# A change to a kernel

A Trainium2 kernel in raw Bass. Each change is traced through the code before it is run; then its result is given, and at the end why.

## The inputs

From the reference program:

~~~python
kernel_name = 'mk_decoder_preln_d2_seqx_r4_004f61'
~~~

The reference program's inputs, by name, type and shape:

~~~text
x: float32 [32, 100, 256]
ctx_768: float32 [32, 361, 192]
mask_BxS2_bk0: bool [32, 361]
mask_1x1xSxS2_bk0: bool [1, 1, 100, 361]
L0_attn_w_qkv: float32 [256, 768]
L0_attn_w_proj: float32 [256, 256]
L0_xattn_ln_x_g: float32 [192]
L0_xattn_ln_x_b: float32 [192]
L0_xattn_ln_l_g: float32 [256]
L0_xattn_ln_l_b: float32 [256]
L0_xattn_qn_g: float32 [64]
L0_xattn_kn_g: float32 [64]
L0_xattn_Wq: float32 [256, 256]
L0_xattn_Wkv: float32 [512, 192]
L0_xattn_Wlkv: float32 [512, 256]
L0_xattn_Wo: float32 [256, 256]
L0_xattn_bo: float32 [256]
L0_ffn_in_proj_w: float32 [768, 256]
L0_ffn_in_proj_b: float32 [768]
L0_ffn_out_proj_w: float32 [256, 256]
L0_ffn_out_proj_b: float32 [256]
L0_ffn_gate_w: float32 [8, 256]
L0_ffn_gate_b: float32 [8]
L0_ffn_expert_w: float32 [8, 256, 256]
L0_ffn_expert_b: float32 [8, 256]
L0_ffn_ln1_w: float32 [256]
L0_ffn_ln1_b: float32 [256]
L0_ffn_ln2_w: float32 [256]
L0_ffn_ln2_b: float32 [256]
L1_attn_wq: float32 [256, 256]
L1_attn_bq: float32 [256]
L1_attn_wk: float32 [256, 256]
L1_attn_bk: float32 [256]
L1_attn_wv: float32 [256, 256]
L1_attn_bv: float32 [256]
L1_attn_wo: float32 [256, 256]
L1_attn_bo: float32 [256]
L1_attn_w1: float32 [16, 256]
L1_attn_b1: float32 [256]
L1_attn_w2: float32 [256, 16]
L1_attn_b2: float32 [16]
L1_attn_hadamard: float32 [8, 8]
L1_attn_rot: float32 [16, 8, 3]
L1_xattn_ln_gamma: float32 [256]
L1_xattn_ln_beta: float32 [256]
L1_xattn_Wq: float32 [256, 1024]
L1_xattn_Wkv: float32 [192, 2048]
L1_xattn_Wo: float32 [1024, 256]
L1_xattn_bo: float32 [256]
L1_ffn_shared_w1: float32 [1024, 256]
L1_ffn_shared_w2: float32 [256, 1024]
L1_ffn_experts_w1: float32 [8, 1024, 256]
L1_ffn_experts_w2: float32 [8, 256, 1024]
L1_ffn_gate_w: float32 [8, 256]
~~~

## The kernel

This version passes the check below. Parts that the changes do not touch are left out, as marked.

~~~python
from contextlib import ExitStack
import numpy as np
import concourse.bass as bass
from concourse import mybir
ALU = mybir.AluOpType
ACT = mybir.ActivationFunctionType
AX = mybir.AxisListType
F32 = mybir.dt.float32
BF16 = mybir.dt.bfloat16
U8 = mybir.dt.uint8
I32 = mybir.dt.int32
B, S, D = 32, 100, 256
# ... lines 13 to 17 left out
RG = P // ROWS
XH, XD = 4, 64
WH, WD = 16, 64
WI = WH * WD
WM = WI // P
NE = 8
HID = 4 * D
HM = HID // P
LANES = 2
PAIRS = B // LANES
BANK = 512
BANKS = 8 // LANES
MASKED = -1e30
CTX_TILES = [(0, P), (P, P), (2 * P, CTX - 2 * P)]
NT = len(CTX_TILES)
CTX_CHUNKS = [(0, P), (P, CD - P)]
QT = NH // RG
class Fields(dict):
    def __getattr__(self, name):
        return self[name]
def head_at(r, e, c):
    return 2 * RG * c + 2 * r + e
def semaphores(nc, ctx, phase, names):
    return Fields(**{n: ctx.enter_context(nc.semaphore(f"{phase}_{n}")) for n in names.split()})
def buffers(nc, ctx, phase, **shapes):
    return Fields(**{n: ctx.enter_context(nc.sbuf_tensor(f"{phase}_{n}", s, F32)) for n, s in shapes.items()})
def lanes_of(eng, pair):
    return [(lane, eng.snap(pair * LANES + lane), eng.snap(pair * LANES + lane + 1)) for lane in range(LANES)]
def norm_of(nc, ctx, name):
    m = buffers(nc, ctx, name, stats=[S, LANES, 6], meanvar=[S, LANES, 2], vareps=[S, LANES, 1], rstd=[S, LANES, 1], hold=[S, 1])
    m.done = semaphores(nc, ctx, name, "stats meanvar vareps rstd")
    return m
def norm_stats(nc, dve, m, lanes, rows):
    for lane, b, n in lanes:
        nc.vector.bn_stats(m.stats[:, lane, :], rows(lane, b)).then_inc(m.done.stats, 1)
    dve.wait_ge(m.done.stats, lanes[-1][2])
    nc.vector.memset(m.hold[:, :], 0.0)
    for lane, b, n in lanes:
        nc.vector.bn_aggr(m.meanvar[:, lane, :], m.stats[:, lane, :]).then_inc(m.done.meanvar, 1)
def norm_root(nc, pool, g, m, lane, n):
    pool.wait_ge(m.done.meanvar, n)
    nc.gpsimd.tensor_tensor(m.vareps[:, lane, :], m.meanvar[:, lane, 1:2], g.eps[0:S, :], ALU.add).then_inc(m.done.vareps, 1)
    pool.wait_ge(m.done.vareps, n)
    nc.gpsimd.tensor_tensor(m.rstd[:, lane, :], m.vareps[:, lane, :], g.neg_half[0:S, 0:1], ALU.pow).then_inc(m.done.rstd, 1)
def norm_apply(nc, dve, m, lane, n, out, rows, done):
    dve.wait_ge(m.done.rstd, n)
    nc.vector.tensor_scalar(out, rows, m.meanvar[:, lane, 0:1], m.rstd[:, lane, :], ALU.subtract, ALU.mult).then_inc(done, 1)
def turn(nc, g, out, rows, chunks):
    for c in range(chunks):
        last = nc.tensor.transpose(out[:, c * S:(c + 1) * S], rows[:, c * P:(c + 1) * P], g.ident[0:S, 0:S])
    return last
def causal_phase(nc, g, w, mixture):
    name = "mix" if mixture else "self"
    ROWS_AT, QK_AT = (2, 3) if mixture else (1, 2)
    TWO = 2 * D
    with ExitStack() as ctx:
        s = semaphores(nc, ctx, name, "ones y yT_ready yT qk_ready q k v_ready v heads_ready rowsum heads headsT_ready headsT proj_ready added")
        a = [semaphores(nc, ctx, f"{name}{r}", "scores_ready rowmax shifted probs turned_ready probsT") for r in range(RG)]
        t = buffers(nc, ctx, name, y=[S, LANES, D], yT=[P, 2 * DC, S], q=[P, LANES, DC, P // HD, S], k=[P, LANES, DC, S],
                    v=[S, LANES, NH, HD + 1], rowmax=[S, 2, QT], probs=[S, 2, QT * S], probsT=[S, 2, QT * S],
                    rowsum=[S, NH], heads=[S, D], headsT=[P, DC, S])
# ... lines 79 to 85 stand in the diff
                        gmax=[S, 1, 1], gexp=[S, 1, NE], gsum=[S, 1, 1], grec=[S, 1, 1], gates=[S, 1, NE], above=[S, 1, NE, NE],
                        equal=[S, 1, NE, NE], rank=[S, 1, NE], coef=[S, 1, NE], coefT=[NE, S], sum=[S, D])
            m2, m3 = norm_of(nc, ctx, name + "_ln1"), norm_of(nc, ctx, name + "_ln2")
        bank = lambda k: g.psum[:, k, :]
        scores = lambda r: g.psum[0:S, r % 2, 0:QT * S]
        turned, out_bank, make, side = bank(2), bank(3), bank(4), bank(7)
        heads_out = out_bank[0:S, 0:NH * (HD + 1)].rearrange("s (h d) -> s h d", d=HD + 1)
        chunks = lambda ps, k: ps[:, 0:k * S].rearrange("p (c s) -> p c s", s=S)
        by_head = lambda rows: rows.rearrange("s (j k) -> s j k", k=S)
        block = ctx.enter_context(nc.Block())
        def batches(eng, run):
            run(None, (0, 0, 1), (1, 1, 2))
            with eng.Fori(0, PAIRS - 1) as pair:
                some = [(k % LANES, eng.snap(pair * LANES + k) if k else eng.snap(pair * LANES), eng.snap(pair * LANES + (k + 1))) for k in range(LANES + 2)]
                for k in range(1, LANES + 1):
                    run(some[k - 1], some[k], some[k + 1])
            run((0, B - 2, B - 1), (1, B - 1, B), None)
        FIRST, LAST = (0, 0, 1), (1, B - 1, B)
        @block.sync
        def _(sp):
            if not mixture:
                for sem, dst, src in g.loads:
                    sp.dma_start(dst, src).then_inc(sem, 16)
        @block.gpsimd
        def _(pool):
            if not mixture:
                nc.gpsimd.memset(g.eps[:, :], 1e-5).then_inc(g.loaded.filled, 1)
                nc.gpsimd.memset(g.neg_half[:, :], -0.5).then_inc(g.loaded.filled, 1)
            pool.wait_ge(g.loaded.filled, 2)
            nc.gpsimd.memset(t.v[:, :, :, HD:HD + 1], 1.0).then_inc(s.ones, 1)
            if mixture:
                pool.wait_ge(g.loaded.mix, g.total.mix)
            def rope(batch):
                lane, b, n = batch
                pool.wait_ge(s.y, n)
                y2 = t.y[:, lane, :].rearrange("s (f two) -> s f two", two=2)
                b2 = u.rope_b[:, :].rearrange("s (f two) -> s f two", two=2)
                sin2 = w.sin[:, :].rearrange("s (f two) -> s f two", two=2)
                nc.gpsimd.tensor_tensor(u.rope_a[:, :], t.y[:, lane, :], w.cos[:, :], ALU.mult)
                nc.gpsimd.tensor_tensor(b2[:, :, 0], y2[:, :, 1], sin2[:, :, 0], ALU.mult)
                nc.gpsimd.tensor_tensor(b2[:, :, 1], y2[:, :, 0], sin2[:, :, 1], ALU.mult).then_inc(z.rope_parts, 1)
                pool.wait_ge(z.rope_parts, n)
                nc.gpsimd.tensor_tensor(u.rope[:, :], u.rope_a[:, :], u.rope_b[:, :], ALU.add).then_inc(z.rope, 1)
            def first_norm(batch):
                lane, b, n = batch
                pool.wait_ge(z.normed, n)
                nc.gpsimd.tensor_tensor(u.after[:, :], u.after[:, :], w.ln1_w[:, :], ALU.mult).then_inc(z.x1_scaled, 1)
                pool.wait_ge(z.x1_scaled, n)
                nc.gpsimd.tensor_tensor(u.x1[:, :], u.after[:, :], w.ln1_b[:, :], ALU.add).then_inc(z.x1, 1)
            def add_rows(batch):
                lane, b, n = batch
                norm_root(nc, pool, g, m3, lane, n)
                pool.wait_ge(z.out, n)
                nc.gpsimd.tensor_tensor(u.sum[:, :], u.sum[:, :], w.ln2_w[:, :], ALU.mult).then_inc(z.out_scaled, 1)
# ... lines 140 to 155 stand in the diff
            if mixture:
# ... lines 157 to 163 stand in the diff
            pe.wait_ge(g.loaded.first, g.total.first)
            pe.wait_ge(s.ones, 1)
            if mixture:
                pe.wait_ge(g.loaded.mix, g.total.mix)
            src = DC if mixture else 0
            def make_rows(batch):
                lane, b, n = batch
                pe.wait_ge(s.y, n)
                if b is not FIRST[1]:
                    pe.wait_ge(s.v, pe.snap(n - 1))
                last = turn(nc, g, make, t.y[:, lane, :], DC)
                if mixture:
                    pe.wait_ge(z.rope, n)
                    last = turn(nc, g, make[:, DC * S:], u.rope[:, :], DC)
                last.then_inc(s.yT_ready, 1)
            def make_qk(batch):
                lane, b, n = batch
                pe.wait_ge(s.yT, n)
                for m in range(2 * DC):
                    for c in range(DC):
                        last = nc.tensor.matmul(make[:, m * S:(m + 1) * S], w.qkv[:, c, m * P:(m + 1) * P], t.yT[:, src + c, :],
                                                start=(c == 0), stop=(c == DC - 1))
                last.then_inc(s.qk_ready, 1)
            def make_v(batch):
                lane, b, n = batch
                pe.wait_ge(s.k, n)
                for c in range(DC):
                    last = nc.tensor.matmul(make[0:S, 0:D], t.yT[:, c, :], w.qkv[:, c, 2 * D:3 * D], start=(c == 0), stop=(c == DC - 1))
                last.then_inc(s.v_ready, 1)
            def score(batch, r):
                lane, b, n = batch
                if r == 0:
                    pe.wait_ge(s.k, n)
                nc.tensor.matmul(scores(r), g.ident_b[0:S, 0:S], g.causal[:, :], start=True, stop=False)
                for e in range(2):
                    for c in range(DC):
                        at = (e * DC + c) * S
                        last = nc.tensor.matmul(scores(r)[:, at:at + S], t.q[:, lane, c, 2 * r + e, :], t.k[:, lane, c, :],
                                                start=False, stop=(e == 1 and c == DC - 1))
                last.then_inc(a[r].scores_ready, 1)
            def turn_probs(batch, r):
                lane, b, n = batch
                pe.wait_ge(a[r].probs, n)
                if r > 0:
                    pe.wait_ge(a[r - 1].probsT, n)
                for j in range(QT):
                    last = nc.tensor.transpose(turned[0:S, j * S:(j + 1) * S], t.probs[:, r % 2, j * S:(j + 1) * S], g.ident[0:S, 0:S])
                last.then_inc(a[r].turned_ready, 1)
            def by_v(before, batch, r):
                lane, b, n = batch
                pe.wait_ge(a[r].probsT, n)
                if r == 0:
                    pe.wait_ge(s.v, n)
                    if before:
                        pe.wait_ge(s.added, before[2])
                for e in range(2):
                    for c in range(DC):
                        h, at = head_at(r, e, c), (e * DC + c) * S
                        last = nc.tensor.matmul(heads_out[:, h, :], t.probsT[:, r % 2, at:at + S], t.v[:, lane, h, :], start=True, stop=True)
                if r == RG - 1:
                    last.then_inc(s.heads_ready, 1)
# ... lines 225 to 227 left out
            def gate(batch):
                pe.wait_ge(z.x1T, batch[2])
                for c in range(DC):
                    nc.tensor.matmul(side[0:S, 0:NE], u.x1T[:, c, :], w.gate[:, c, :], start=(c == 0), stop=False)
                nc.tensor.matmul(side[0:S, 0:NE], g.ones[0:1, 0:S], w.gate_b[:, :], start=False, stop=True).then_inc(z.gates_ready, 1)
            def experts(batch, k):
                if k >= 2:
                    pe.wait_ge(z.added[2 * k - 3], batch[2])
                for c in range(DC):
                    last = nc.tensor.matmul(bank(5 + k % 2)[0:S, :], u.x1T[:, c, :], w.expert[:, c, k * TWO:(k + 1) * TWO], start=(c == 0), stop=(c == DC - 1))
                last.then_inc(z.experts_ready[k], 1)
            def biases(batch):
                pe.wait_ge(z.coef, batch[2])
                nc.tensor.transpose(side[0:NE, 0:S], u.coef[:, 0, :], g.ident[0:S, 0:S]).then_inc(z.coefT_ready, 1)
                pe.wait_ge(z.coefT, batch[2])
                nc.tensor.matmul(side[0:S, 0:D], u.coefT[:, :], w.expert_b[:, :], start=True, stop=True).then_inc(z.bias_ready, 1)
            def run(before, batch, after):
                lane, b, n = batch
                mix = before if mixture else None
                for r in range(RG):
                    if r < RG - 1:
                        score(batch, r + 1)
                    if mix and r == 1:
                        turn_x1(mix)
                    if mix and r == 2:
                        gate(mix)
                    if after and r == ROWS_AT:
                        make_rows(after)
                    if after and r == QK_AT:
                        make_qk(after)
                    turn_probs(batch, r)
                    if r > 0:
                        by_v(before, batch, r - 1)
                if mix:
                    experts(mix, 0)
                if after and not mixture:
                    make_v(after)
                by_v(before, batch, RG - 1)
                if mix:
                    experts(mix, 1)
                if after and mixture:
                    make_v(after)
                if after:
                    score(after, 0)
                if mix:
                    biases(mix)
                pe.wait_ge(s.heads, n)
                turn(nc, g, turned, t.heads[:, :], DC).then_inc(s.headsT_ready, 1)
                if mix:
                    experts(mix, 2)
                pe.wait_ge(s.headsT, n)
                for c in range(DC):
                    last = nc.tensor.matmul(out_bank[0:S, 0:D], t.headsT[:, c, :], w.proj[:, c, :], start=(c == 0), stop=(not mixture and c == DC - 1))
                if mixture:
                    last = nc.tensor.matmul(out_bank[0:S, 0:D], g.ones[0:1, 0:S], w.proj_b[:, :], start=False, stop=True)
                last.then_inc(s.proj_ready, 1)
                if mix:
                    experts(mix, 3)
            make_rows(FIRST)
            make_qk(FIRST)
            make_v(FIRST)
            score(FIRST, 0)
            batches(pe, run)
# ... lines 291 to 296 stand in the diff
                for k in range(2, NE // 2):
                    experts(LAST, k)
        @block.scalar
        def _(act):
            act.wait_ge(g.loaded.first, g.total.first)
            if mixture:
                act.wait_ge(g.loaded.mix, g.total.mix)
            def keep_rows(batch):
                act.wait_ge(s.yT_ready, batch[2])
                k = 2 * DC if mixture else DC
                nc.scalar.copy(t.yT[:, 0:k, :], chunks(make, k)).then_inc(s.yT, 1)
            def keep_k(batch):
                lane, b, n = batch
                act.wait_ge(s.q, n)
                rows = make[:, DC * S:2 * DC * S]
                if mixture:
                    for c in range(DC):
                        last = nc.scalar.activation(t.k[:, lane, c, :], rows[:, c * S:(c + 1) * S], ACT.Identity, bias=w.in_b[:, DC + c:DC + c + 1])
                else:
                    last = nc.scalar.copy(t.k[:, lane, :, :], chunks(rows, DC))
                last.then_inc(s.k, 1)
            def keep_v(batch):
                lane, b, n = batch
                act.wait_ge(s.v_ready, n)
                nc.scalar.copy(t.v[:, lane, :, 0:HD], make[0:S, 0:D].rearrange("s (h d) -> s h d", d=HD)).then_inc(s.v, 1)
            def weigh(batch, r):
                act.wait_ge(a[r].shifted, batch[2])
                nc.scalar.activation(t.probs[:, r % 2, :], t.probs[:, r % 2, :], ACT.Exp).then_inc(a[r].probs, 1)
            def keep_x1(batch):
                act.wait_ge(z.x1T_ready, batch[2])
                nc.scalar.copy(u.x1T[:, :, :], chunks(side, DC)).then_inc(z.x1T, 1)
            def weigh_gates(batch):
                act.wait_ge(z.gmax, batch[2])
                nc.scalar.activation(u.gexp[:, 0, :], side[0:S, 0:NE], ACT.Exp, bias=u.gmax[:, 0, :]).then_inc(z.gexp, 1)
            def keep_coef(batch):
                act.wait_ge(z.coefT_ready, batch[2])
                nc.scalar.copy(u.coefT[:, :], side[0:NE, 0:S]).then_inc(z.coefT, 1)
            def run(before, batch, after):
                lane, b, n = batch
                mix = before if mixture else None
                for r in range(RG):
                    if mix and r == 1:
                        keep_x1(mix)
                    if after and r == ROWS_AT:
                        keep_rows(after)
                    act.wait_ge(a[r].turned_ready, n)
                    nc.scalar.copy(t.probsT[:, r % 2, :], turned[0:S, 0:QT * S]).then_inc(a[r].probsT, 1)
                    if r < RG - 1:
                        weigh(batch, r + 1)
                    if mix and r == 2:
                        weigh_gates(mix)
                    if after and r == QK_AT:
                        keep_k(after)
                if after:
                    keep_v(after)
                if mix:
                    keep_coef(mix)
                act.wait_ge(s.headsT_ready, n)
                if mixture:
                    for c in range(DC):
                        last = nc.scalar.activation(t.headsT[:, c, :], turned[:, c * S:(c + 1) * S], ACT.Identity, bias=w.in_b[:, 2 * DC + c:2 * DC + c + 1])
# ... lines 358 to 367 left out
            if mixture:
                keep_x1(LAST)
                weigh_gates(LAST)
                keep_coef(LAST)
        @block.vector
        def _(dve):
            dve.wait_ge(g.loaded.first, g.total.first)
            if mixture:
# ... lines 376 to 380 left out
                norm_apply(nc, dve, m1, lane, n, t.y[:, lane, :], g.x[:, b, :], s.y)
            def keep_q(batch):
                lane, b, n = batch
                dve.wait_ge(s.qk_ready, n)
                for c in range(DC):
                    rows = make[:, c * S:(c + 1) * S].unsqueeze(1).broadcast_to([P, P // HD, S])
                    own = g.own_scaled[:, :].unsqueeze(2).broadcast_to([P, P // HD, S])
                    if mixture:
                        last = nc.vector.scalar_tensor_tensor(t.q[:, lane, c, :, :], rows, w.in_b[:, c:c + 1], own, ALU.add, ALU.mult)
                    else:
                        last = nc.vector.tensor_tensor(t.q[:, lane, c, :, :], rows, own, ALU.mult)
                last.then_inc(s.q, 1)
            def shift(batch, r):
                lane, b, n = batch
                dve.wait_ge(a[r].scores_ready, n)
                nc.vector.reduce_max(t.rowmax[:, r % 2, :], by_head(scores(r)), AX.X).then_inc(a[r].rowmax, 1)
                dve.wait_ge(a[r].rowmax, n)
                nc.vector.tensor_tensor(by_head(t.probs[:, r % 2, :]), by_head(scores(r)), t.rowmax[:, r % 2, :].unsqueeze(2).broadcast_to([S, QT, S]),
                                        ALU.subtract).then_inc(a[r].shifted, 1)
            def divide(batch):
                lane, b, n = batch
                dve.wait_ge(s.heads_ready, n)
                nc.vector.reciprocal(t.rowsum[:, :].unsqueeze(2), heads_out[:, :, HD:HD + 1]).then_inc(s.rowsum, 1)
                dve.wait_ge(s.rowsum, n)
                nc.vector.tensor_tensor(t.heads[:, :].rearrange("s (h d) -> s h d", d=HD), heads_out[:, :, 0:HD],
                                        t.rowsum[:, :].unsqueeze(2).broadcast_to([S, NH, HD]), ALU.mult).then_inc(s.heads, 1)
            def first_norm(batch):
                lane, b, n = batch
                norm_apply(nc, dve, m2, lane, n, u.after[:, :], u.after[:, :], z.normed)
            def peak_gates(batch):
                dve.wait_ge(z.gates_ready, batch[2])
                nc.vector.reduce_max(u.gmax[:, 0, :], side[0:S, 0:NE], AX.X, negate=True).then_inc(z.gmax, 1)
            def choose(batch):
                n = batch[2]
                dve.wait_ge(z.gexp, n)
                nc.vector.reduce_sum(u.gsum[:, 0, :], u.gexp[:, 0, :], AX.X).then_inc(z.gsum, 1)
                dve.wait_ge(z.gsum, n)
                nc.vector.reciprocal(u.grec[:, 0, :], u.gsum[:, 0, :]).then_inc(z.grec, 1)
                dve.wait_ge(z.grec, n)
                nc.vector.tensor_scalar(u.gates[:, 0, :], u.gexp[:, 0, :], u.grec[:, 0, :], None, ALU.mult).then_inc(z.gates, 1)
                top_two(nc, dve, g, [(0, batch[1], n)], u, z, u.gates)
                dve.wait_ge(z.rank, n)
                nc.vector.scalar_tensor_tensor(u.coef[:, 0, :], u.rank[:, 0, :], 2.0, u.gates[:, 0, :], ALU.is_lt, ALU.mult).then_inc(z.coef, 1)
            def add_biases(batch):
                dve.wait_ge(z.bias_ready, batch[2])
                nc.vector.tensor_tensor(u.sum[:, :], u.x1[:, :], side[0:S, 0:D], ALU.add).then_inc(z.sum0, 1)
            def add_experts(batch, k):
                n = batch[2]
                dve.wait_ge(z.experts_ready[k], n)
                for e in (2 * k, 2 * k + 1):
                    dve.wait_ge(z.added[e - 1] if e else z.sum0, n)
                    nc.vector.scalar_tensor_tensor(u.sum[:, :], bank(5 + k % 2)[0:S, e % 2 * D:(e % 2 + 1) * D], u.coef[:, 0, e:e + 1], u.sum[:, :],
                                                   ALU.mult, ALU.add).then_inc(z.added[e], 1)
            def second_stats(batch):
                dve.wait_ge(z.added[NE - 1], batch[2])
                norm_stats(nc, dve, m3, [batch], lambda lane, b: u.sum[:, :])
            def second_norm(batch):
                lane, b, n = batch
                norm_apply(nc, dve, m3, lane, n, u.sum[:, :], u.sum[:, :], z.out)
            def run(before, batch, after):
                lane, b, n = batch
# ... lines 442 to 449 stand in the diff
                    if after and r == 0:
                        apply(after)
                    if mix and r == 2:
                        peak_gates(mix)
                    if after and r == QK_AT:
                        keep_q(after)
                if mix:
                    choose(mix)
# ... lines 458 to 463 stand in the diff
                        add_experts(mix, k)
                dve.wait_ge(s.proj_ready, n)
                if mixture:
                    nc.vector.tensor_tensor(u.after[:, :], t.y[:, lane, :], out_bank[0:S, 0:D], ALU.add).then_inc(s.added, 1)
                    dve.wait_ge(s.added, n)
                    norm_stats(nc, dve, m2, [batch], lambda lane, b: u.after[:, :])
# ... lines 470 to 477 stand in the diff
            apply(FIRST)
            keep_q(FIRST)
# ... lines 480 to 488 stand in the diff
                second_stats(LAST)
                second_norm(LAST)
def top_two(nc, dve, g, lanes, u, z, gates):
    for lane, b, n in lanes:
        dve.wait_ge(z.gates, n)
        mine = gates[:, lane, :].unsqueeze(2).broadcast_to([S, NE, NE])
        other = gates[:, lane, :].unsqueeze(1).broadcast_to([S, NE, NE])
        nc.vector.tensor_tensor(u.above[:, lane, :, :], other, mine, ALU.is_gt)
        nc.vector.tensor_tensor(u.equal[:, lane, :, :], other, mine, ALU.is_equal).then_inc(z.cmp, 1)
    for lane, b, n in lanes:
        dve.wait_ge(z.cmp, n)
        nc.vector.tensor_tensor(u.equal[:, lane, :, :], u.equal[:, lane, :, :], g.before[:, :, :], ALU.mult).then_inc(z.ties, 1)
    for lane, b, n in lanes:
        dve.wait_ge(z.ties, n)
        nc.vector.tensor_tensor(u.above[:, lane, :, :], u.above[:, lane, :, :], u.equal[:, lane, :, :], ALU.add).then_inc(z.behind, 1)
    for lane, b, n in lanes:
        dve.wait_ge(z.behind, n)
        nc.vector.reduce_sum(u.rank[:, lane, :], u.above[:, lane, :, :], AX.X).then_inc(z.rank, 1)
def normed_cross_phase(nc, g, w, ctx_in):
    KT = NT + 1
    KEYS = NT * P + S
    PAD = (CTX, NT * P)
    width = [P] * NT + [S]
    with ExitStack() as ctx:
        s = semaphores(nc, ctx, "cross", "zeroed ones bias gain y yy yT_ready lT cstats cmeanvar cvareps crstd cn ctxT_ready ctxT_act ctxT_dve "
                       "q_ready qsq qsum qclip qroot qn kv_ready kv_act ksum kclip kroot kn kqT_ready kT qT pick scores_ready rowmax "
                       "probs turned_ready probsT_act probsT_dve heads_ready rowsum heads headsT_ready headsT proj_ready")
        raw_loaded = [ctx.enter_context(nc.semaphore(f"cross_ctx_loaded{lane}")) for lane in range(LANES)]
        t = buffers(nc, ctx, "cross", y=[S, LANES, D], yy=[S, LANES, D], lT=[P, LANES, DC, P], raw=[P, LANES, NT, CD], cn=[P, LANES, NT, CD],
                    cstats=[P, LANES, NT, 6], cmeanvar=[P, LANES, NT, 2], cvareps=[P, LANES, NT], crstd=[P, LANES, NT], chold=[P, 1],
                    ctxT0=[P, LANES, NT * P], ctxT1=[CD - P, LANES, NT * P], qsq=[S, LANES, D], qsum=[S, LANES, XH], qclip=[S, LANES, XH],
                    qroot=[S, LANES, XH], ksum=[P, LANES, KT * XH], kclip=[P, LANES, KT * XH],
                    kroot=[P, LANES, KT * XH], v=[P, LANES, KT, XH, XD + 1], kT=[P, LANES, DC, KT * P], qT=[P, LANES, DC, S],
                    rowmax=[S, LANES, XH], probs=[P, LANES, XH, KEYS], probsT=[P, LANES, KT, XH * S], rowsum=[S, LANES, XH],
                    gain=[P, 1])
        t.kn = t.probs[:, :, :, :].rearrange("p l h k -> p l (h k)")[:, :, 0:KT * D].rearrange("p l (t d) -> p l t d", d=D)
        t.ksq, t.qn = t.kn, t.qsq
        t.heads, t.headsT = t.y, t.qT
        bias = ctx.enter_context(nc.sbuf_tensor("cross_bias", [B, KEYS], BF16))
        pick = ctx.enter_context(nc.sbuf_tensor("cross_pick", [B, LANES, S], BF16))
        m1, m2 = norm_of(nc, ctx, "cross_ln"), norm_of(nc, ctx, "cross_ln_l")
        bank = lambda lane, k: g.psum[:, lane * BANKS + k, :]
        banks = lambda lane, a, b: g.psum[:, lane * BANKS + a:lane * BANKS + b, :]
        block = ctx.enter_context(nc.Block())
        def load_ctx(sp, lane, b):
            whole = (NT - 1) * P
            sp.dma_start(t.raw[:, lane, 0:NT - 1, :], ctx_in[b, 0:whole, :].rearrange("(t p) d -> p t d", p=P)).then_inc(raw_loaded[lane], 16)
            sp.dma_start(t.raw[0:CTX - whole, lane, NT - 1, :], ctx_in[b, whole:CTX, :]).then_inc(raw_loaded[lane], 16)
        @block.sync
        def _(sp):
            sp.wait_ge(s.zeroed, 1)
            for lane in range(LANES):
                load_ctx(sp, lane, lane)
            with sp.Fori(1, PAIRS) as pair:
                for lane, b, n in lanes_of(sp, pair):
                    sp.wait_ge(s.cn, sp.snap(b - 1))
                    load_ctx(sp, lane, b)
        @block.gpsimd
        def _(pool):
            nc.gpsimd.memset(t.raw[:, :, NT - 1, :], 0.0).then_inc(s.zeroed, 1)
            nc.gpsimd.memset(t.lT[:, :, :, :], 0.0).then_inc(s.ones, 1)
            nc.gpsimd.memset(t.v[:, :, :, :, XD:XD + 1], 1.0).then_inc(s.ones, 1)
            nc.gpsimd.memset(bias[:, :], MASKED).then_inc(s.ones, 1)
            with pool.Fori(0, PAIRS) as pair:
# ... lines 553 to 555 left out
                for lane, b, n in lanes:
                    nc.gpsimd.tensor_copy(pick[:, lane, :], g.ident_b[0:B, b].unsqueeze(1).broadcast_to([B, S])).then_inc(s.pick, 1)
                for lane, b, n in lanes:
                    norm_root(nc, pool, g, m2, lane, n)
                for lane, b, n in lanes:
                    pool.wait_ge(s.cmeanvar, n)
                    nc.gpsimd.tensor_tensor(t.cvareps[:, lane, :], t.cmeanvar[:, lane, :, 1], g.eps[:, :].broadcast_to([P, NT]), ALU.add).then_inc(s.cvareps, 1)
# ... lines 563 to 680 left out
        def _(dve):
# ... lines 682 to 687 left out
            with dve.Fori(0, PAIRS) as pair:
# ... lines 689 to 719 left out
                for lane, b, n in lanes:
                    dve.wait_ge(s.ctxT_ready, n)
                    nc.vector.tensor_scalar(t.ctxT1[:, lane, :], bank(lane, 2)[0:CD - P, 0:NT * P], w.ln_x1[:, 0:1], w.ln_x1[:, 1:2],
                                            ALU.mult, ALU.add).then_inc(s.ctxT_dve, 1)
# ... lines 724 to 759 left out
                for lane, b, n in lanes:
                    dve.wait_ge(s.proj_ready, n)
                    nc.vector.tensor_tensor(g.x[:, b, :], g.x[:, b, :], bank(lane, 2)[0:S, 0:D], ALU.add)
# ... lines 763 to 770 left out
def rotation_phase(nc, g, w):
    STEPS = len(GROUPS) * RG
    with ExitStack() as ctx:
        s = semaphores(nc, ctx, "rot", "filled folded_ready folded turns whole_i whole near angle size cosine sine k_bias y yT_ready yT mean_ready mean "
                       "k_norms_ready k_norms kT_ready kmin spread_in spread_ready ends q_norms_ready span inverse ratios ratio heads headsT_ready headsT "
                       "proj_ready added")
# ... lines 777 to 807 left out
        FIRST = (0, *pair_of(None, 0))
# ... lines 809 to 816 left out
        def _(pe):
# ... lines 818 to 883 left out
            def run(pr, after):
                n = pr[2]
                for k in range(STEPS):
                    if 0 < k < STEPS - 1:
                        first_layer(pr, k + 1)
                    elif k == STEPS - 1 and after:
# ... lines 890 to 892 left out
                    elif k == 2 and after:
                        pe.wait_ge(s.mean, n)
                        make_rows(after)
                    elif k == 4 and after:
                        make_qk(after, 0)
                    elif k == 11:
                        norms(pr, 1, s.k_norms_ready)
                    elif k == 12:
# ... lines 901 to 907 left out
                    elif k == 9:
                        pe.wait_ge(squares[0], n)
                        mix(pr, 1, side)
                    elif k == 13:
# ... lines 912 to 937 left out
                if after:
                    pe.wait_ge(s.added, n)
# ... lines 940 to 948 left out
        def _(act):
# ... lines 950 to 978 left out
            def run(pr, after):
                n = pr[2]
                for k in range(STEPS):
                    if 0 < k < STEPS - 1:
                        tanh(pr, k + 1)
                    elif k == STEPS - 1 and after:
# ... lines 985 to 988 left out
                    elif k == 2 and after:
                        keep_rows(after)
                    elif k == 4 and after:
                        keep_k(after, 0)
                    elif k == 8:
                        square(pr, 0, side)
                    elif k == 9:
# ... lines 996 to 1016 left out
        def _(dve):
# ... lines 1018 to 1025 left out
            nc.vector.scalar_tensor_tensor(t.near[:, :, :], t.turns[:, :, :], -TWO_PI_HI, t.near[:, :, :], ALU.mult, ALU.add).then_inc(s.near, 1)
            dve.wait_ge(s.near, 1)
            nc.vector.scalar_tensor_tensor(t.near[:, :, :], t.turns[:, :, :], -TWO_PI_LO, t.near[:, :, :], ALU.mult, ALU.add).then_inc(s.near, 1)
# ... lines 1029 to 1033 left out
            nc.vector.tensor_scalar(t.size[:, :, :], t.size[:, :, :], -1.0, float(np.pi / 2), ALU.mult, ALU.add).then_inc(s.size, 1)
# ... lines 1035 to 1048 left out
            def keep_q(pr, lane):
                dve.wait_ge(qk_ready[lane], pr[2])
                for e in range(2):
                    for c in range(DC):
                        at = (e * DC + c) * S
                        last = nc.vector.tensor_scalar(t.q[:, pr[0], lane, 0, at:at + S], make[:, c * S:(c + 1) * S], w.qk_b[:, c:c + 1],
                                                       w.half[:, e:e + 1], ALU.add, ALU.mult)
                last.then_inc(q_kept[lane], 1)
            def turn_by(pr, group):
# ... lines 1058 to 1060 left out
                for table, out in ((t.cos, t.by_cos), (t.sin, t.by_sin)):
                    last = nc.vector.scalar_tensor_tensor(out[:, lane, part, :].rearrange("p (j s) -> p j s", s=S), rows, t.b2[:, :],
                                                          table[:, pr[1], :].unsqueeze(2).broadcast_to([P, ROTATED, S]), ALU.add, ALU.mult)
                last.then_inc(turned[group], 1)
            def run(pr, after):
# ... lines 1066 to 1069 left out
                for k in range(STEPS):
                    if k == 4 and after:
                        keep_q(after, 0)
                    elif k == 11:
# ... lines 1074 to 1085 left out
                    elif k == 13:
# ... lines 1087 to 1107 left out
                for lane, b, nb in pr[3]:
                    last = nc.vector.tensor_tensor(g.x[:, b, :], g.x[:, b, :], by_lane(vec(1))[:, lane, :], ALU.add)
                last.then_inc(s.added, 1)
# ... lines 1111 to 1124 left out
def wide_cross_phase(nc, g, w, ctxT_in):
    TMAX = WIDE_TILES[0][1]
    with ExitStack() as ctx:
        s = semaphores(nc, ctx, "wide", "ones bias turned_zero any_key any_inverse any y headsT_ready headsT_act headsT_dve proj_ready added")
# ... lines 1129 to 1142 left out
        def batches(eng, run):
# ... lines 1144 to 1148 left out
            run((0, B - 2, B - 1, PAIRS), (1, B - 1, B, PAIRS))
            run((1, B - 1, B, PAIRS), None)
        FIRST = (0, 0, 1, 1)
# ... lines 1152 to 1169 left out
        def _(pe):
# ... lines 1171 to 1174 left out
            def make(batch, u):
# ... lines 1176 to 1186 left out
                elif kind == "k":
                    nc.tensor.matmul(make_bank[:, 0:CTX], w.k0[:, i * P:(i + 1) * P], t.c0[:, lane, :], start=True, stop=False)
                    last = nc.tensor.matmul(make_bank[:, 0:CTX], w.k1[:, i * P:(i + 1) * P], t.c1[:, lane, :], start=False, stop=True)
                elif kind == "q":
# ... lines 1191 to 1225 left out
            def run(batch, after):
                lane, b, n, pairs = batch
                for i in range(ITEMS):
# ... lines 1229 to 1231 left out
                    elif after:
# ... lines 1233 to 1235 left out
                    elif after and end:
# ... lines 1237 to 1249 left out
                    elif after and end:
# ... lines 1251 to 1265 left out
                if after:
                    make(after, BETWEEN + 4)
                    pe.wait_ge(s.added, n)
# ... lines 1269 to 1272 left out
        def keep(eng, copy, scaled, batch, u):
# ... lines 1274 to 1280 left out
            elif kind == "k":
                last = copy(t.kT[:, lane, i, :], make_bank[:, 0:CTX])
            elif kind == "q":
# ... lines 1284 to 1289 left out
        def _(act):
# ... lines 1291 to 1300 left out
            def run(batch, after):
                lane, b, n, pairs = batch
                for i in range(ITEMS):
# ... lines 1304 to 1306 left out
                    elif after:
# ... lines 1308 to 1310 left out
                    elif end:
# ... lines 1312 to 1316 left out
                    elif end:
# ... lines 1318 to 1328 left out
        def _(dve):
# ... lines 1330 to 1357 left out
            def run(batch, after):
# ... lines 1359 to 1361 left out
                for i in range(ITEMS):
# ... lines 1363 to 1365 left out
                    elif after:
# ... lines 1367 to 1371 left out
                    elif end:
# ... lines 1373 to 1379 left out
                    elif end:
# ... lines 1381 to 1387 left out
                nc.vector.scalar_tensor_tensor(g.x[:, b, :], out_bank[0:S, 0:D], t.any[:, :], g.x[:, b, :], ALU.mult, ALU.add).then_inc(s.added, 1)
# ... lines 1389 to 1395 left out
EXPERTS = NE + 1
# ... lines 1397 to 1399 left out
UNITS = B // UNIT
def gate_phase(nc, g, w, f):
    with ExitStack() as ctx:
        z = semaphores(nc, ctx, "gate", "ones y yT_ready yT kept gates_ready gates gmax gexp cmp ties behind rank chosen gsum grec coef coefT_ready coefT")
        u = buffers(nc, ctx, "gate", y=[S, LANES, D], yT=[P, LANES, DC, S], gates=[S, LANES, NE], gmax=[S, LANES, 1], gexp=[S, LANES, NE],
                    above=[S, LANES, NE, NE], equal=[S, LANES, NE, NE], rank=[S, LANES, NE], chosen=[S, LANES, NE], gsum=[S, LANES, 1],
                    grec=[S, LANES, 1], coef=[S, LANES, EXPERTS])
        m1 = norm_of(nc, ctx, "gate_ln")
        bank = lambda lane, k: g.psum[:, lane * BANKS + k, :]
        block = ctx.enter_context(nc.Block())
        @block.gpsimd
        def _(pool):
            nc.gpsimd.memset(u.coef[:, :, 0:1], 1.0).then_inc(z.ones, 1)
            nc.gpsimd.memset(f.sum[:, :, :], 0.0)
# ... lines 1414 to 1421 left out
        def _(pe):
            pe.wait_ge(g.loaded.moe, g.total.moe)
            with pe.Fori(0, PAIRS) as pair:
# ... lines 1425 to 1428 left out
                for lane, b, n in lanes:
                    pe.wait_ge(z.yT, n)
                    for c in range(DC):
                        last = nc.tensor.matmul(bank(lane, 1)[0:S, 0:NE], u.yT[:, lane, c, :], w.gate[:, c, :], start=(c == 0), stop=(c == DC - 1))
                    last.then_inc(z.gates_ready, 1)
                for lane, b, n in lanes:
                    pe.wait_ge(z.coef, n)
                    pe.wait_ge(z.kept, n)
                    nc.tensor.transpose(bank(lane, 2)[0:EXPERTS, 0:S], u.coef[:, lane, :], g.ident[0:S, 0:S]).then_inc(z.coefT_ready, 1)
        @block.scalar
        def _(act):
            with act.Fori(0, PAIRS) as pair:
# ... lines 1441 to 1447 left out
                for lane, b, n in lanes:
                    act.wait_ge(z.coefT_ready, n)
                    nc.scalar.copy(f.coefT[:, bass.ds(b * S, S)], bank(lane, 2)[0:EXPERTS, 0:S]).then_inc(z.coefT, 1)
        @block.vector
        def _(dve):
            dve.wait_ge(z.ones, 1)
            with dve.Fori(0, PAIRS) as pair:
# ... lines 1455 to 1458 left out
                for lane, b, n in lanes:
                    dve.wait_ge(z.gates_ready, n)
                    nc.vector.tensor_copy(u.gates[:, lane, :], bank(lane, 1)[0:S, 0:NE]).then_inc(z.gates, 1)
# ... lines 1462 to 1478 left out
def experts_phase(nc, g, w, f, w1_in, w2_in):
    with ExitStack() as ctx:
# ... lines 1481 to 1485 left out
        out_ready, scaled, added = (s.out_ready0, s.out_ready1), (s.scaled0, s.scaled1), (s.added0, s.added1)
# ... lines 1487 to 1538 left out
        def _(pool):
            with pool.Fori(0, EXPERTS // RING) as turn_:
                for k in range(RING):
                    with pool.Fori(0, UPAIRS) as pair:
                        for lane, unit, n in units(pool, turn_, k, pair):
                            for c in range(DC):
                                pool.wait_ge(scaled[c], pool.snap(n + 1))
                                part = f.sum[:, c, bass.ds(unit * UT, UT)]
                                nc.gpsimd.tensor_tensor(part, part, t.scaled[:, lane, c, :], ALU.add).then_inc(added[c], 1)
        @block.vector
        def _(dve):
            with dve.Fori(0, EXPERTS // RING) as turn_:
                for k in range(RING):
                    with dve.Fori(0, UPAIRS) as pair:
                        todo = units(dve, turn_, k, pair)
                        for lane, unit, n in todo:
                            nc.vector.tensor_scalar(t.row[:, lane, :], f.coefT[:, bass.ds(unit * UT, UT)], g.ident[0:EXPERTS, turn_ * RING + k].unsqueeze(1), None,
# ... lines 1556 to 1563 left out
                        dve.wait_ge(added[DC - 1], dve.snap(todo[-1][2] + 1))
def finish_phase(nc, g, f, out):
    with ExitStack() as ctx:
        s = semaphores(nc, ctx, "finish", "part turned_ready rows")
        stored = [ctx.enter_context(nc.semaphore(f"finish_stored{lane}")) for lane in range(LANES)]
        t = buffers(nc, ctx, "finish", part=[P, LANES, DC, S])
        bank = lambda lane, k: g.psum[:, lane * BANKS + k, :]
        block = ctx.enter_context(nc.Block())
        @block.gpsimd
        def _(pool):
            for b in range(LANES):
                nc.gpsimd.tensor_copy(t.part[:, b, :, :], f.sum[:, :, b * S:(b + 1) * S]).then_inc(s.part, 1)
            with pool.Fori(1, PAIRS) as pair:
                for lane, b, n in lanes_of(pool, pair):
                    pool.wait_ge(s.rows, pool.snap(b - 1))
                    nc.gpsimd.tensor_copy(t.part[:, lane, :, :], f.sum[:, :, bass.ds(b * S, S)]).then_inc(s.part, 1)
# ... lines 1580 to 1588 left out
        def _(dve):
            with dve.Fori(0, PAIRS) as pair:
                for lane, b, n in lanes_of(dve, pair):
                    dve.wait_ge(s.turned_ready, n)
                    nc.vector.tensor_tensor(g.x[:, b, :], g.x[:, b, :], bank(lane, 0)[0:S, 0:D], ALU.add).then_inc(s.rows, 1)
        @block.sync
        def _(sp):
            with sp.Fori(0, PAIRS) as pair:
                for lane, b, n in lanes_of(sp, pair):
                    sp.wait_ge(s.rows, n)
                    sp.dma_start(out[b], g.x[:, b, :]).then_inc(stored[lane], 16)
            for lane in range(LANES):
                sp.wait_ge(stored[lane], 16 * PAIRS)
# ... lines 1602 to 1606 left out
def decoder(nc, i, out):
    with ExitStack() as ctx:
        sb = lambda n, shape, dt=F32: ctx.enter_context(nc.sbuf_tensor(n, shape, dt))
        g = Fields(x=sb("x", [S, B, D]), ident=sb("ident", [P, P]), ident_b=sb("ident_b", [P, P], BF16),
                            causal=sb("causal", [S, QT * S], BF16), own_scaled=sb("own_scaled", [P, P // HD]), ones=sb("ones", [NH, P]),
                            before=sb("before", [S, NE, NE]), eps=sb("eps", [P, 1]), neg_half=sb("neg_half", [P, 32]))
        g.psum = ctx.enter_context(nc.psum_tensor("banks", [P, 8, BANK], F32))
# ... lines 1614 to 1624 left out
        with ExitStack() as late, ExitStack() as early:
            moe_w = Fields(gate=sb("w_moe_gate", [P, DC, NE]))
# ... lines 1627 to 1631 left out
            for n in ("ident", "ident_b", "causal", "own_scaled", "ones", "before"):
# ... lines 1633 to 1635 left out
            load("first", g.x[:, 2:B, :], i["x"][2:B].rearrange("b s d -> s b d"))
            cross_w = Fields(**{n: weight(early, "cross", "cross_" + n, shape) for n, shape in dict(
                q=[P, DC, D], kv0=[P, 2 * D], kv1=[CD - P, 2 * D], lkv=[P, DC, 2 * D], proj=[P, DC, D], proj_b=[1, D], ln_l=[P, 2 * DC],
                ln_x0=[P, 2], ln_x1=[CD - P, 2], qn_g=[P, 1], kn_g=[P, 1]).items()}, mask=weight(early, "cross", "cross_mask", [B, CTX], U8))
            mix_w = Fields(**{n: weight(early, "mix", "mix_" + n, shape) for n, shape in dict(
                qkv=[P, DC, 3 * D], in_b=[P, 3 * DC], proj=[P, DC, D], proj_b=[1, D], gate=[P, DC, NE], gate_b=[1, NE], expert=[P, DC, NE * D],
                expert_b=[NE, D], ln1_w=[S, D], ln1_b=[S, D], ln2_w=[S, D], ln2_b=[S, D], cos=[S, D], sin=[S, D]).items()})
# ... lines 1643 to 1658 left out
            f = Fields(yT=sb("moe_yT", [P, DC, B * S]), coefT=sb("moe_coefT", [EXPERTS, B * S]), sum=sb("moe_sum", [P, DC, B * S]))
# ... lines 1660 to 1670 left out
def constants():
# ... lines 1672 to 1678 left out
    e = np.arange(NE)
    row, of = np.arange(P)[:, None], np.arange(VROWS)[None, :]
    part_of = lambda part: ((row // VROWS == of // NQ) & (row % VROWS == part * NQ + of % NQ)).astype(f)
    return dict(
# ... lines 1683 to 1686 left out
        before=np.broadcast_to((e[None, :] < e[:, None]).astype(f), (S, NE, NE)).copy(),
# ... lines 1688 to 1693 left out
def kernel(**inputs):
# ... lines 1695 to 1700 left out
    arrays = dict(constants(), x=a["x"],
        self_qkv=rows(a["L0_attn_w_qkv"]), self_proj=rows(a["L0_attn_w_proj"]),
        mix_qkv=rows(a["L0_ffn_in_proj_w"].T), mix_in_b=cols(a["L0_ffn_in_proj_b"]), mix_proj=rows(a["L0_ffn_out_proj_w"].T),
        mix_proj_b=a["L0_ffn_out_proj_b"].reshape(1, D), mix_gate=rows(a["L0_ffn_gate_w"].T), mix_gate_b=a["L0_ffn_gate_b"].reshape(1, NE),
        mix_expert=rows(a["L0_ffn_expert_w"].transpose(2, 0, 1).reshape(D, NE * D)), mix_expert_b=a["L0_ffn_expert_b"],
# ... lines 1706 to 1728 left out
    program(nc, arrays, (B, S, D))
    r = run_bass_kernel_spmd(nc, [{f"in_{n}": v for n, v in arrays.items()}], core_ids=[0])
    return r.results[0]["out"]
~~~

## The check

Each version is built for the chip and then run in the instruction-level simulator with its race detector on. The run must end, and the outputs must be finite and agree with the reference within bounds. A version can fail by a data race, a semaphore race, a deadlock, NaN or inf, wrong values, a read of memory that it has not written, or a refusal by the build. The simulator fills memory that was never written with NaN and refuses most reads of bytes that still belong to an earlier tile.

## Change 1, to the kernel above

~~~diff
--- before.py
+++ after.py
@@ -79,7 +79,7 @@
         m1 = norm_of(nc, ctx, name + "_ln")
         if mixture:
             z = semaphores(nc, ctx, name, "rope_parts rope x1_scaled x1 x1T_ready x1T gates_ready gmax gexp gsum grec gates cmp ties behind rank coef "
-                           "coefT_ready coefT bias_ready sum0 normed moe_rows out_scaled out_shifted out")
+                           "coefT_ready coefT bias_ready sum0 normed out_scaled out_shifted out stored")
             z.experts_ready = [ctx.enter_context(nc.semaphore(f"{name}_experts_ready{k}")) for k in range(NE // 2)]
             z.added = [ctx.enter_context(nc.semaphore(f"{name}_added{e}")) for e in range(NE)]
             u = buffers(nc, ctx, name + "_m", rope=[S, D], rope_a=[S, D], rope_b=[S, D], after=[S, D], x1=[S, D], x1T=[P, DC, S],
@@ -140,16 +140,15 @@
                 pool.wait_ge(z.out_scaled, n)
                 nc.gpsimd.tensor_tensor(u.sum[:, :], u.sum[:, :], w.ln2_b[:, :], ALU.add).then_inc(z.out_shifted, 1)
                 pool.wait_ge(z.out_shifted, n)
-                nc.gpsimd.tensor_tensor(g.x[:, b, :], g.x[:, b, :], u.sum[:, :], ALU.add)
+                nc.gpsimd.tensor_tensor(g.x[:, b, :], g.x[:, b, :], u.sum[:, :], ALU.add).then_inc(z.stored, 1)
             def run(before, batch, after):
                 if after:
                     norm_root(nc, pool, g, m1, after[0], after[2])
                 if mixture:
-                    if before:
-                        first_norm(before)
                     if after:
                         rope(after)
                     norm_root(nc, pool, g, m2, batch[0], batch[2])
+                    first_norm(batch)
                     if before:
                         add_rows(before)
             norm_root(nc, pool, g, m1, 0, 1)
@@ -157,7 +156,6 @@
                 rope(FIRST)
             batches(pool, run)
             if mixture:
-                first_norm(LAST)
                 add_rows(LAST)
         @block.tensor
         def _(pe):
@@ -291,6 +289,7 @@
             if mixture:
                 turn_x1(LAST)
                 gate(LAST)
+                pe.wait_ge(z.added[NE - 1], B - 1)
                 for k in range(2):
                     experts(LAST, k)
                 biases(LAST)
@@ -442,8 +441,6 @@
                 mix = before if mixture else None
                 if after:
                     stats(after)
-                if mix:
-                    first_norm(mix)
                 for r in range(RG):
                     if r < RG - 1:
                         shift(batch, r + 1)
@@ -458,6 +455,8 @@
                 divide(batch)
                 if after:
                     shift(after, 0)
+                elif mix:
+                    dve.wait_ge(z.stored, mix[2] - 1)
                 if mix:
                     add_biases(mix)
                     for k in range(2):
@@ -470,8 +469,11 @@
                 else:
                     nc.vector.tensor_tensor(g.x[:, b, :], g.x[:, b, :], out_bank[0:S, 0:D], ALU.add).then_inc(s.added, 1)
                 if mix:
-                    for k in range(2, NE // 2):
-                        add_experts(mix, k)
+                    add_experts(mix, 2)
+                if mixture:
+                    first_norm(batch)
+                if mix:
+                    add_experts(mix, 3)
                     second_stats(mix)
                     second_norm(mix)
             stats(FIRST)
@@ -480,9 +482,9 @@
             shift(FIRST, 0)
             batches(dve, run)
             if mixture:
-                first_norm(LAST)
                 peak_gates(LAST)
                 choose(LAST)
+                dve.wait_ge(z.stored, B - 1)
                 add_biases(LAST)
                 for k in range(NE // 2):
                     add_experts(LAST, k)
~~~

### Trace

1. The hunks, in order.
 - Semaphore list of `z`: `moe_rows` goes, `stored` comes.
 - Pool `add_rows`: the final `g.x` add now increments `z.stored`.
 - Pool `run`: `first_norm(before)` becomes `first_norm(batch)`, placed after `norm_root(... m2 ...)` and before `add_rows(before)`. The trailing `first_norm(LAST)` goes.
 - PE tail: `pe.wait_ge(z.added[NE - 1], B - 1)` before the last experts (banks 5 and 6).
 - DVE `run`: `first_norm(mix)` goes from the top. `elif mix: dve.wait_ge(z.stored, mix[2] - 1)` is added. `first_norm(batch)` goes between `add_experts(mix, 2)` and `add_experts(mix, 3)`.
 - DVE tail: `first_norm(LAST)` goes, `dve.wait_ge(z.stored, B - 1)` comes.

2. Names and counts. `z.stored` is created in the list, and the number of semaphores is unchanged. No printed line uses `z.moe_rows`; lines 225–227, 358–367 and 376–380 are left out and cannot be checked. `first_norm` now runs once in every `run`: batch n=1 in `run(None, FIRST, ...)`, 2..31 in the loop's trips and the tail, 32 in the run with `after=None`. That gives 32 increments of `normed`, `x1_scaled` and `x1`, in order of n, on both engines. In the self phase `mixture` is false, so `m2` is not touched.

3. Does the new DVE wait close a cycle? In run n, DVE does `u.after = t.y + out_bank`, then `norm_stats(m2)`, then `add_experts(mix, 2)`, then waits `m2.rstd >= n`. Pool in run n does `norm_root(m1, n+1)`, `rope(n+1)`, `norm_root(m2, n)`. The first needs `stats(after)`, at the top of DVE's run; the second needs `s.y` n+1, from `apply(after)` at r=0; the third needs the m2 meanvar just issued. All precede the wait. Pool's `first_norm(n)` then takes `normed` n, and `add_rows(n-1)` takes m3's meanvar and `z.out`, which DVE makes after `first_norm(n)`. DVE's `second_norm(n-1)` needs m3's rstd, which Pool reaches after `first_norm(n)`; `normed` n was already set. No cycle there.

4. PE in the same place. `experts(mix, 2)` waits `added[1]`, made before DVE waits `proj_ready`. `experts(mix, 3)` waits `added[3]`, also earlier. `add_experts(mix, 3)` waits `experts_ready[3]`, which PE issues after `proj_ready`. PE does not wait for `normed` of n until the next run's `turn_x1`. It goes forward.

5. Can `u.after` be overwritten while Pool still reads it? Run n+1 on DVE rewrites `u.after` after `peak_gates(mix)` for n, which waits `gates_ready` n. PE's `gate` waits `x1T` n, behind the transpose of x1 n. The wait on `z.x1` inside `turn_x1` is in left-out lines, though the transposed data come from there. Given that wait, Pool has finished both reads. In-place use: `bn_stats` was waited through `m.done.stats` before `bn_aggr`, and rstd depends on meanvar, so `norm_apply` writes after them.

6. Can Pool overwrite `u.x1` of n-1 too early? Its write of x1 n needs `normed` n. DVE reads x1 n-1 in `add_biases(mix)`, whose `sum0` is waited by `add_experts(mix, 0)`, before `first_norm(n)`. PE's transpose of x1 n-1 came at r=1 of run n, and the gates of n-1 that DVE consumed in `choose(mix)` depend on it. Both readers are finished.

7. Bank 7, `side`. `turn_x1` of n-1 in run n writes it after x1 n-1, so after `normed` n-1, itself behind the completed `add_biases` of n-2 in DVE run n-1. Inside a batch the order is transpose, ACT copy, gate, DVE max, ACT exp (waiting `gmax`), biases (waiting `coef`), DVE add. The earlier placement of x1 does not overtake the last reader.

8. Banks 5 and 6: previously `normed` came after the whole of the preceding run; now x1 can exist while `add_experts(..., 3)` is pending. In run n, `experts(n-1, 0)` follows `turn_probs(n, 1)`, which waits `a[1].probs` n. That comes from DVE's `shift(batch, 1)` in run n, behind `second_stats` of n-2 and its wait on `added[7]`. So both banks have been read. In the tail no shift stands in between: after run 32 PE goes to `turn_x1(LAST)` and `gate(LAST)`, possibly while DVE reads bank 6 for 31. The new wait asks `added[7] >= 31`. Counts: batches 1..31 have passed by the end of DVE's run 32, so it is reachable and sufficient. The gate itself uses bank 7, last read for 31 before `normed` 32.

9. `u.x1T`: ACT's `keep_x1` for the next batch waits `x1T_ready`, an increment of PE behind `experts(..., 3)` of the former batch. The Trainium skill's TensorE page says matmuls start and complete in program order, so the older reads are done. This covers `LAST` as well.

10. `u.sum`, the heaviest question: DVE's `add_biases(n-1)` in run n overwrites it; Pool's `add_rows(n-2)` in run n-1 reads it last. Before, the chain ran through Pool's `first_norm`, which followed that read; now x1 n-1 precedes `add_rows(n-2)` on Pool, so that link is lost. With `after` present, DVE's `apply(n+1)` in run n waits `m1.rstd` n+1, and Pool issues it in run n after `add_rows(n-2)`. Is issue order enough here? The GPSIMD page says each core finishes its share of one instruction before starting the next, and an instruction completes when all cores have; both use partitions 0..99. Hence the rstd increment follows every core's read. Example n=3: `add_rows(1)` in Pool run 2, then rstd 4, then DVE `add_biases(2)`.

11. With `after=None`, n=32, mix n=31: no rstd 33 exists, and the `elif` waits `stored >= 30`. `add_rows(30)` ran in Pool run 31, after `out` 30 from DVE run 31: reachable, and it covers the read. In the tail, `stored >= 31` waits for `add_rows(31)` of Pool run 32; that needs `out` 31, which DVE has given at the end of run 32. Only Pool increments `stored`, always in order, so each wait has one meaning.

12. Remaining scratch. `u.coef` for the next batch is written in `choose`, after DVE's own `added[7]` was waited and after PE's transposition was consumed through `bias_ready`. `u.rope` is ordered by `s.y` and by DVE's prior `qk_ready`, neither touched. m2's lane buffers are made and used inside one run; m3 keeps its order. `g.x` of a row has no new reader.

13. Weighing: no certain fault and no possible one was found in the printed code. The riskiest access is the write of `u.sum` by `add_biases` in a middle trip, closed by `dve.wait_ge(m.done.rstd, n)` inside `apply(after)`, and at the ends by the two `z.stored` waits. The forecast is a pass, with residual doubt over unseen lines and how strictly Pool order is credited.

Verdict before the run: it passes the check (chance of passing: 89 in 100).

### Result

The version passed the check.

## Why change 1 passed

A near version failed with a data race:

~~~text
PsumBankConflict: PSUM bank conflict (core 0): PE WRITE(banks) and the earlier DVE READ(banks) both use PSUM bank 6, partitions 0-31, and nothing orders them: the earlier instruction is DVE instruction #2904 and engine PE is only synchronized with DVE instructions through #2902.
[cut]
~~~

From that version to this one:

~~~diff
--- before.py
+++ after.py
@@ -290,4 +290,5 @@
                 turn_x1(LAST)
                 gate(LAST)
+                pe.wait_ge(z.added[NE - 1], B - 1)
                 for k in range(2):
                     experts(LAST, k)
~~~

The easiest place to break is the tail, where `experts(LAST, 1)` writes bank 6 (`bank(5 + k % 2)`). `experts` waits on `z.added` only `if k >= 2`, so its k=0 and k=1 carry no guard of their own.

The code supplies the rule. In run 32, DVE now issues `first_norm(batch)` before `add_experts(mix, 3)`, which reads bank 6 for batch 31. Pool can then make x1 of batch 32, and PE can pass `turn_x1(LAST)` and `gate(LAST)` with those reads outstanding. In the kernel before the change `first_norm(LAST)` on DVE stood after `batches(dve, run)`, so `normed` 32 came after them. In middle trips `turn_probs(batch, 1)` waits for `probs`, behind a later DVE `shift`, itself behind the wait on `added[7]`. In the tail only `pe.wait_ge(z.added[NE - 1], B - 1)` does this: added[7] >= 31.

The near version lacks just that line. Its message says PE WRITE against DVE READ on bank 6, with PE synchronized with DVE only through #2902 while the reader is #2904. The reader is likely one of the two reads in `add_experts(mix, 3)` for batch 31; the message names no source line. Bank 5 was read by `add_experts(mix, 2)` before `first_norm`, so it was not exposed.

The trace in hindsight. Step 8 decided it: bank 6 for 31 may still be read, and the wait "asks `added[7] >= 31`". The near run confirms that need.

Step 2 is false in "2..31 in the loop's trips and the tail": 15 trips of 2 runs cover all of 2..31, and the run with `after=None` is batch 32. The total of 32 stands.

Step 13 ranked `u.sum` as riskiest; the `apply(after)` link and the `z.stored` waits stood in the passing run, and no run shows the version without them (not run). Step 5 assumed the `z.x1` wait in left-out lines, and step 9 the `x1T_ready` increment there. The pass shows the simulator found the ordering sufficient; it settles nothing about the chip.

To carry over. When a producer step is moved ahead of the last reads of the previous batch, check in the drained tail what still holds the next PSUM writes back, especially bank reuses such as k=0 and k=1 that carry no wait of their own.
